# A change to a kernel

A Trainium2 kernel in raw Bass. Each change is traced through the code before it is run; then its result is given, and at the end why.

## The inputs

From the reference program:

~~~python
kernel_name = 'mk_xattn_ffn_d1_seqx_r4_3b887f'
~~~

The reference program's inputs, by name, type and shape:

~~~text
x: float32 [8, 512, 256]
ctx_1024: float32 [8, 1024, 256]
mask_BxS2_bf1: bool [8, 1024]
L0_xattn_Wq: float32 [1024, 256]
L0_xattn_Wkv: float32 [2048, 256]
L0_xattn_Wout: float32 [256, 1024]
L0_xattn_b_out: float32 [256]
L0_ffn_ln1_g: float32 [256]
L0_ffn_ln1_b: float32 [256]
L0_ffn_w1: float32 [1024, 256]
L0_ffn_b1: float32 [1024]
L0_ffn_ln2_g: float32 [1024]
L0_ffn_ln2_b: float32 [1024]
L0_ffn_w2: float32 [256, 1024]
L0_ffn_b2: float32 [256]
~~~

## The kernel

This version passes the check below. Parts that the changes do not touch are left out, as marked.

~~~python
from contextlib import ExitStack
import concourse.bass as bass
from concourse import mybir
ALU = mybir.AluOpType
ACT = mybir.ActivationFunctionType
F32 = mybir.dt.float32
F32R = mybir.dt.float32r
BF16 = mybir.dt.bfloat16
U8 = mybir.dt.uint8
P = 128
B, NQ, NKV, D = 8, 512, 1024, 256
HEADS, DH = 16, 64
QT = NQ // P
DC = D // P
QUAD = 4
PAIR = QUAD // 2
QUADS = HEADS // QUAD
STEPS = B * QUADS
SLOTS = QUAD * QT
KC = NKV // P
NH = NKV // 512
HID = 1024
HC = HID // P
EPS = 1e-5
# ... lines 25 to 42 left out
TILES_IN = [("xn", 0), ("xn", 1), ("ctx", 0), ("ctx", 1), ("ctx", 2), ("ctx", 3)]
RAW = 2
HALVES = 2
CHUNKS = D // DH
KEYS = 256
# ... lines 48 to 60 stand in the diff
    return not isinstance(at[0], int) or 0 <= step(at) + dn < STEPS
def wait(eng, sem, i, per, off):
    if isinstance(i, int) and per * i + off <= 0:
        return
    assert isinstance(i, int) or per + off > 0
# ... lines 66 to 79 left out
    eng.sem_inc(passed, 1)
def wait_for(eng, sem, count):
    if count > 0:
        eng.wait_ge(sem, count)
# ... lines 84 to 90 stand in the diff
    x = (s - lag) % SLOTS
    return (s - lag) // SLOTS, x // QT, x % QT
def run_loop(eng, body):
    for n in range(-1, STEPS + 2):
        body((n // QUADS, n % QUADS))
class Weights:
# ... lines 97 to 102 stand in the diff
    with ExitStack() as ctx:
        sb = lambda name, shape, dt=F32: ctx.enter_context(nc.sbuf_tensor(name, shape, dt))
        sem = lambda name: ctx.enter_context(nc.semaphore(name))
        rows, xn, yrow = sb("n_rows", [P, QT, D]), sb("n_xn", [P, QT, D]), sb("n_y", [P, QT, D])
        xnt = sb("n_xnt", [P, DC, NQ])
        bout, b2_row = sb("n_bout", [P, D]), sb("b2_row", [P, D])
        ident, ones, half = sb("n_ident", [P, P]), sb("n_ones", [P, P]), sb("n_half", [P, QT])
        stats, mv = sb("n_stats", [P, QT, 6]), sb("n_mv", [P, QT, 2])
        var, rstd = sb("n_var", [P, QT]), sb("n_rstd", [P, QT])
        w1_raw, w2_raw = sb("w1_raw", [P, DC * HID]), sb("w2_raw", [P, HC * D])
        above, below = sb("above", [P, HC * D]), sb("below", [P, HC * D])
        abs_part, w_scale, w_mean = sb("abs_part", [P, 2]), sb("w_scale", [P, 2]), weights.scale
        n2_sb, n2_cols = sb("n2_sb", [P, HC]), sb("n2_cols", [P, HC, P])
        b1_raw, b1_scaled, b1_hi = sb("b1_raw", [2, HID]), sb("b1_scaled", [2, HID]), sb("b1_hi", [2, HID], F32R)
        b1_parts, b1_made = sb("b1_parts", [2, HID], F32R), sem("b1_made")
        ps = ctx.enter_context(nc.psum_tensor("n_ps", [P, DC, NQ], F32))
# ... lines 119 to 121 left out
        stat, aggr, vared, rstded = sem("n_stat"), sem("n_aggr"), sem("n_vared"), sem("n_rstd_s")
# ... lines 123 to 126 left out
        with nc.Block() as block:
            @block.sync
            def _(sp):
                sp.dma_start(rows[:], x[0].rearrange("(t p) d -> p t d", p=P)).then_inc(loaded, 16)
# ... lines 131 to 133 left out
                for dst, src in ((b1_raw, b1), (b2_row, b2)):
                    sp.dma_start(dst[:], src.unsqueeze(0).partition_broadcast(dst.shape[0])).then_inc(vec_in, 16)
# ... lines 136 to 138 left out
                for t in range(HALVES):
                    for h in range(HALVES):
                        first = 0 if h == t else DC
                        sp.dma_start(xnT[0, t, :, first:first + DC],
                                     xnt[h * DH:(h + 1) * DH, :, t * TOKENS:(t + 1) * TOKENS]).then_inc(stored, 16)
                sp.wait_ge(b1_made, 1)
                sp.dma_start(b1_kept, b1_parts[:].bitcast(F32)).then_inc(stored, 16)
                sp.wait_ge(stored, 96)
            @block.gpsimd
            def _(pool):
                pool.dma_start(bout[:], b_out.unsqueeze(0).partition_broadcast(P)).then_inc(bias_in, 16)
                pool.memset(half[:], -0.5).then_inc(const, 1)
                pool.memset(ones[:], 1.0).then_inc(const, 1)
                pool.memset(ident[:], 0.0).then_inc(ident0, 1)
# ... lines 153 to 156 left out
                pool.wait_ge(vared, 1)
                pool.tensor_tensor(rstd[:], var[:], half[:], ALU.pow).then_inc(rstded, 1)
# ... lines 159 to 181 left out
            def _(act):
                for w, src, dst in ((1, w2_raw, below), (0, w1_raw, above)):
                    act.wait_ge(w_in[w], 16)
                    act.activation(dst[:], src[:], ACT.Abs, accum_out=abs_part[:, w:w + 1]).then_inc(absed, 1)
# ... lines 186 to 191 left out
                act.activation(xnt[:], ps[:], ACT.Copy).then_inc(copied, 1)
            @block.vector
            def _(dve):
# ... lines 195 to 203 left out
                dve.tensor_scalar(var[:], mv[:, :, 1], EPS, None, ALU.add).then_inc(vared, 1)
                dve.wait_ge(rstded, 1)
# ... lines 206 to 215 left out
                then(dve.tensor_scalar(w_mean[:], sum_ps[:, 0:2], 1.0 / (HID * D), 1e-5, ALU.mult, ALU.max))
                then(dve.reciprocal(w_scale[:], w_mean[:]))
                then(dve.reciprocal(w_mean[:], w_scale[:]))
                for w, src, t in ((1, w2_raw, weights.t2), (0, w1_raw, weights.t1)):
                    scale = w_scale[:, w:w + 1]
                    then(dve.tensor_scalar(above[:], src[:], scale, 0.5, ALU.mult, ALU.is_gt))
                    then(dve.tensor_scalar(below[:], src[:], scale, -0.5, ALU.mult, ALU.is_lt))
                    dve.tensor_tensor(t[:].rearrange("p c n -> p (c n)"), above[:], below[:], ALU.subtract)\
                        .then_inc(ternary, 1)
                    dve.wait_ge(ternary, 2 - w)
                dve.wait_ge(vec_in, 48)
                then(dve.tensor_scalar(b1_scaled[:], b1_raw[:], w_scale[0:2, 0:1], None, ALU.mult))
                then(dve.tensor_copy(b1_hi[:], b1_scaled[:]))
# ... lines 229 to 235 stand in the diff
def main_stage(nc, x, b_out, ctxT, mask, wq, wk, wv, wo, xnT, y, g1, n1, g2, weights, b1_kept, out):
    with ExitStack() as ctx:
        sb = lambda name, shape, dt=F32: ctx.enter_context(nc.sbuf_tensor(name, shape, dt))
        sem = lambda name: ctx.enter_context(nc.semaphore(name))
        raw_w = sb("raw_w", [P, 2, 512])
        wo_hi, wo_lo = (sb(f"wo_{x}", [P, PAIR, D], F32R) for x in ("hi", "lo"))
        v_sb = sb("v_sb", [P, 2, QUAD, KC, DH])
        probs = sb("probs", [P, 2 * QT, NKV])
        pt = sb("pt", [P, QT, 2, NQ])
        unit_raw = sb("unit_raw", [P, 2, 512])
        u_half, u_raw = sb("u_half", [P, NQ]), sb("u_raw", [P, PAIR, NQ])
        u_hi, u_lo = (sb(f"u_{x}", [P, PAIR, NQ], F32R) for x in ("hi", "lo"))
        y_sb = sb("y_sb", [P, QT, D])
        mask_raw = sb("mask_raw", [P, NKV], U8)
        mask_bias = sb("mask_bias", [P, 2, NKV], BF16)
        low = sb("low", [P, SLOTS])
        x_row, x_n, y_row, x_t = (sb(f"x_{n}", [P, D]) for n in ("row", "n", "y", "t"))
# ... lines 253 to 261 stand in the diff
        t_ps = ctx.enter_context(nc.psum_tensor("t_ps", [P, 2, NQ], F32))
        m_ps = ctx.enter_context(nc.psum_tensor("m_ps", [P, HALVES, 512], F32))
        early, late = ExitStack(), ctx.enter_context(ExitStack())
        sbe = lambda name, shape, dt=F32: early.enter_context(nc.sbuf_tensor(name, shape, dt))
        wq_both = sbe("wq_both", [P, HALVES, 2, DC, QUAD * DH], F32R)
        wq_hi, wq_lo = wq_both[:, :, 0], wq_both[:, :, 1]
        xn_hi, xn_lo = (sbe(f"xn_{x}", [P, CHUNKS, TOKENS], F32R) for x in ("hi", "lo"))
        wk_both = sbe("wk_both", [P, HALVES, 2, DC, QUAD * DH], F32R)
        wk_hi, wk_lo = wk_both[:, :, 0], wk_both[:, :, 1]
        raw_in = sbe("raw_in", [P, RAW, 512])
        ctx_hi, ctx_lo = (sbe(f"ctx_{x}", [P, KC // HALVES, CHUNKS, P], F32R) for x in ("hi", "lo"))
        wv_both = sbe("wv_both", [P, HALVES, 2, DC, QUAD * DH], F32R)
        wv_hi, wv_lo = wv_both[:, :, 0], wv_both[:, :, 1]
        q_both = sbe("q_both", [P, 2, PAIR, 2, NQ], F32R)
        q_hi, q_lo = q_both[:, 0], q_both[:, 1]
        k_hi, k_lo = (sbe(f"k_{x}", [P, QUAD, 512], F32R) for x in ("hi", "lo"))
# ... lines 278 to 284 stand in the diff
        out_sb = sbf("out_sb", [P, 2, QT, D])
        gn, gm = sbf("gn", [P, 2, HID]), sbf("gm", [P, 2, HID])
# ... lines 287 to 293 stand in the diff
        x_normed, y_added = sem("x_normed"), sem("y_added")
        tile_stored = sem("tile_stored")
        loaded = {w: sem(f"loaded_{w}") for w in WEIGHTS}
        piece_in = {(kind, m): sem(f"in_{kind}{m}") for kind, m in TILES_IN}
        split = {k: sem(f"split_{k}") for k in PIECES}
        tile_hi = {k: sem(f"tile_hi_{k}") for k in TILES_OF}
        tile_split = {(k, m): sem(f"tile_split_{k}{m}") for k, m in TILES_IN}
# ... lines 301 to 307 left out
        scored, masked, exped = sem("scored"), sem("masked"), sem("exped")
        inverted, normed = sem("inverted"), sem("normed")
        turned, taken = sem("turned"), [sem("taken_act"), sem("taken_dve")]
        pv = sem("pv")
        q_copied = [sem(f"q_copied{m}") for m in range(PAIR)]
        u_half_ready, u_ready = sem("u_half_ready"), sem("u_ready")
        mask_loaded, bias_ready = sem("mask_loaded"), sem("bias_ready")
# ... lines 315 to 325 stand in the diff
            for kind in kinds:
                eng.wait_ge(unit[kind], PER_QUAD[kind] * STEPS)
        def unit_to_evacuate(s):
            if (s - 1) % SLOTS not in UNITS:
# ... lines 330 to 332 left out
        def part(kind, m, k, q):
            if kind == "q":
                return q[:, m, 0].rearrange("p (t n) -> p t n", t=HALVES)
            return k[:, m // 2 * 2:m // 2 * 2 + 2, m % 2 * KEYS:(m % 2 + 1) * KEYS]
        def halves(tile):
            return tile if len(tile.shape) == 3 else tile.rearrange("p (t n) -> p t n", t=HALVES)
        block = ctx.enter_context(nc.Block())
        @block.sync
        def _(sp):
# ... lines 342 to 374 left out
            def load_tile_in(at, kind, m):
# ... lines 376 to 380 left out
                wait_batch(sp, tile_split[before, m0], at, 1, 2 if p >= RAW else 1)
                dst = raw_in[:, p % RAW]
                if kind == "xn" and m == 0:
                    wait_step(sp, tile_stored, at, 16 * 3, 16 * 3)
                if kind == "ctx":
                    sp.dma_start(dst, ctxT[of_batch(b), :, m].rearrange("o p n -> p (o n)")).then_inc(piece_in[kind, m], 16)
# ... lines 387 to 390 left out
            def load_tile(at):
                if valid(at, 1):
# ... lines 393 to 395 left out
                    rows = x.rearrange("b (t p) d -> (b t) p d", p=P)
# ... lines 397 to 403 left out
            def store_tile_of_xn(at):
                if valid(at, 1):
                    b, tile = at[0] + (at[1] + X_AHEAD) // QT, (at[1] + X_AHEAD) % QT
                    t, cols = tile // HALVES, slice(tile % HALVES * P, (tile % HALVES + 1) * P)
                    wait_step(sp, done["x"], at, 1, 2)
                    for h in range(HALVES):
                        first = 0 if h == t else DC
                        sp.dma_start(xnT[of_batch(b), t, :, first:first + DC, cols].rearrange("o p c q -> p (o c) q"),
                                     x_t[h * DH:(h + 1) * DH].rearrange("p (c q) -> p c q", c=DC)).then_inc(tile_stored, 16)
            def double_queries(at, dn, m):
                if not valid(at, dn):
                    return
                wait_step(sp, done["q"], at, PAIR, PAIR * dn + m + 1)
                for t in range(HALVES):
                    own, other = slice(t * DH, (t + 1) * DH), slice((1 - t) * DH, (2 - t) * DH)
                    sp.dma_start(q_both[own, :, m, 1].bitcast(F32), q_both[other, :, m, 0].bitcast(F32))\
# ... lines 420 to 426 stand in the diff
                sp.wait_ge(out_ready, QT * (b + 1))
                sp.dma_start(out[b].rearrange("(t p) d -> p t d", p=P), out_sb[:, b % 2]).then_inc(out_stored[b % 2], 16)
            def start_feed():
                units_are_over(sp, "q")
                for b in range(2):
                    load_y(b)
                units_are_over(sp, "k")
# ... lines 434 to 440 stand in the diff
                    start_feed()
                if step(at) > STEPS:
                    return
                for kind, m in TILES_IN[:RAW]:
# ... lines 445 to 474 left out
            sp.wait_ge(done["o"], 2 * STEPS)
            sp.dma_start(y[B - 1], y_sb[:]).then_inc(y_stored, 16)
            sp.wait_ge(y_stored, 16 * B)
            sp.wait_ge(tile_stored, 16 * 3 * STEPS)
# ... lines 479 to 482 left out
            for v in range(2):
                sp.wait_ge(out_stored[v], 16 * PAIRS)
        def operands(job):
# ... lines 486 to 490 left out
            return raw_w[:, WEIGHTS.index(kind) % 2].rearrange("p (c n) -> p c n", c=DC), hi[:], lo[:]
        def tile_operands(kind, m):
            src = raw_in[:, TILES_IN.index((kind, m)) % RAW]
            if kind == "ctx":
                return src.rearrange("p (c n) -> p c n", c=CHUNKS), ctx_hi[:, m], ctx_lo[:, m]
            return src.rearrange("p (c n) -> p c n", c=DC), xn_hi[:, DC * m:DC * (m + 1)], xn_lo[:, DC * m:DC * (m + 1)]
        def wait_split(eng, at, kind, dn, count):
            wait_step(eng, split[kind], at, 2 * PIECES[kind], count + 2 * PIECES[kind] * dn)
        def wait_tiles(eng, at, kind, dn, count):
            for m in range(count):
                wait_batch(eng, tile_split[kind, m], at, 1, 1 + (at[1] + dn) // QUADS)
        @block.gpsimd
        def _(pool):
            pool.memset(ident[:], 0.0).then_inc(ident0, 1)
            pool.wait_ge(ident0, 1)
# ... lines 506 to 534 stand in the diff
                    if x == 0:
                        units_are_over(pool, "kv")
                    pool.wait_ge(y_in_s[v], 16 * (x // TILES + 1))
                    wait_for(pool, out_ready, x - TILES + 1)
                    pool.tensor_tensor(yb[:, v, t], y_in[:, v, t], shift_row[:], ALU.add).then_inc(yb_ready, 1)
            def round_and_rest(at, kind, dn, m):
# ... lines 541 to 543 left out
                pool.tensor_scalar(hi, src, 1.0, 1.0, ALU.mult, ALU.mult).then_inc(split[kind], 1)
                if not is_first(at):
                    wait_split(pool, at, kind, dn, 2 * m + 1)
                    pool.tensor_tensor(lo, src, hi.bitcast(F32), ALU.subtract).then_inc(split[kind], 1)
# ... lines 548 to 552 left out
            def split_values(at, kind, dn, m):
                wait_step(pool, u_ready, at, QUAD, QUAD * dn + 2 * (m + 1))
                wait_step(pool, u_half_ready, at, QUAD, QUAD * dn + 2 * (m + 1))
                pool.tensor_tensor(u_raw[:, m], u_raw[:, m], u_half[:], ALU.add).then_inc(u_summed, 1)
# ... lines 557 to 560 left out
            def body(at):
                b, q = at
                for s in range(SLOTS):
                    if s in WEIGHT_SPLITS and has_job(at, *WEIGHT_SPLITS[s][:2]):
                        split_weights(at, *WEIGHT_SPLITS[s])
                    if s == 13 and q == QUADS - 1 and valid(at, 1):
                        wait_batch(pool, mask_loaded, at, 16, 32)
                        wait_step(pool, masked, at, SLOTS, 0)
                        pool.tensor_scalar(mask_bias[:, 0], mask_raw[:], -MASKED, MASKED, ALU.mult,
                                           ALU.add).then_inc(bias_ready, 1)
                    if s == 11 and q == 0 and valid(at, 0):
                        wait_step(pool, masked, at, SLOTS, 0)
                        pool.tensor_scalar(mask_bias[:, 1], mask_raw[:], -MASKED, MASKED, ALU.mult,
                                           ALU.add).then_inc(bias_ready, 1)
                    dn, g, j = at_lag(s, 1)
                    if valid(at, dn):
# ... lines 577 to 579 left out
                        pool.tensor_scalar(tile, tile, rinv[:, t:t + 1], 1.0, ALU.mult, ALU.mult).then_inc(normed, 1)
                    todo = unit_to_evacuate(s)
                    if todo and todo[0] in "kq" and valid(at, todo[1]):
                        kind, dn, m = todo
                        wait_step(pool, unit_hi[kind], at, PER_QUAD[kind], PER_QUAD[kind] * dn + m + 1)
                        pool.tensor_tensor(halves(part(kind, m, k_lo, q_lo)), halves(unit_raw[:, RING.index(UNITS[(s - 1) % SLOTS]) % 2]),
                                           halves(part(kind, m, k_hi, q_hi)).bitcast(F32), ALU.subtract)\
                            .then_inc(done[kind], 1)
                    if s in RESTS_BY_GPSIMD and takes_tiles(at) and not is_first(at):
# ... lines 589 to 591 left out
                        pool.tensor_tensor(lo, src, hi.bitcast(F32), ALU.subtract).then_inc(tile_split[kind, m], 1)
                    if s in VALUE_SPLITS and has_job(at, *VALUE_SPLITS[s][:2]):
                        split_values(at, *VALUE_SPLITS[s])
                    if s == X_VAR and valid(at, 1):
                        wait_step(pool, x_vared, at, 1, 2)
                        pool.tensor_tensor(x_rstd[:], x_var[:], half[:], ALU.pow).then_inc(x_rstded, 1)
                    if s == X_ADD and valid(at, 1):
                        if is_first(at):
# ... lines 600 to 607 stand in the diff
        @block.tensor
        def _(pe):
            def in_halves(hi, lo, at_hi, at_lo, out, rows_in, rows_with, start, stop):
                for w, v in ((hi, at_hi), (hi, at_lo), (lo, at_hi)):
                    first, final = start and w is hi and v is at_hi, stop and w is lo
                    for t in range(HALVES):
                        rows = slice(t * DH, (t + 1) * DH)
                        last = pe.matmul(out(t), rows_in(w[rows]), rows_with(v[rows]), start=first, stop=final)
                return last
            def project(kind, m):
                if kind == "k":
                    pair, sub = m // 2, m % 2
                    for c in range(CHUNKS):
                        last = in_halves(wk_hi, wk_lo, ctx_hi, ctx_lo,
                                         lambda t: m_ps[:, t, 0:KEYS].rearrange("p (a k) -> p a k", a=2),
# ... lines 623 to 640 left out
            def transpose_slot(at, dn, g, j):
# ... lines 642 to 645 left out
                for r in range(2):
                    for t in range(QT):
                        for h in range(2):
                            rows = slice(h * DH, (h + 1) * DH)
# ... lines 650 to 654 left out
            def score(at, s):
                g, j = s // QT, s % QT
                wait_step(pe, exped, at, SLOTS, s - 1)
# ... lines 658 to 668 left out
                last.then_inc(scored, 1)
# ... lines 670 to 715 left out
            def body(at):
                for s in range(SLOTS):
# ... lines 718 to 731 left out
                    if s == X_UNIT and valid(at, 1):
                        wait_step(pe, x_normed, at, 1, 2)
                        for c in range(DC):
                            last = pe.transpose(m_ps[:, 1, c * P:(c + 1) * P], x_n[:, c * P:(c + 1) * P], ident[:])
                        last.then_inc(unit["x"], 1)
                    if jv == QT - 1 and valid(at, dv):
                        values(at, dv, gv, turns)
# ... lines 739 to 744 stand in the diff
                        pe.wait_ge(o_copied, PER_QUAD["o"] * STEPS)
                        pe.wait_ge(o_half, PER_QUAD["o"] * STEPS)
# ... lines 747 to 753 stand in the diff
                    if x == 0:
                        pe.wait_ge(taken[0], STEPS * SLOTS)
# ... lines 756 to 778 stand in the diff
                        pe.wait_ge(taken[1], STEPS * SLOTS)
                    pe.wait_ge(g_lo, x + 1)
                    wait_for(pe, out_ready, x)
                    for c in range(HC):
                        pe.matmul(o_ps[:, 0:D], gt_hi[:, x % 2, c], t2[:, c], start=c == 0, stop=False)
                        last = pe.matmul(o_ps[:, 0:D], gt_lo[:, x % 2, c], t2[:, c], start=False, stop=c == HC - 1)
                    last.then_inc(down, 1)
            pe.wait_ge(ident_ready, 1)
            run_loop(pe, body)
            for f in FEED_LATER:
                feed(f)
        @block.scalar
        def _(act):
            def evacuate(at, s, kind, dn, m):
# ... lines 793 to 808 left out
                if kind == "o":
                    act.activation(unit_raw[:, place % 2], m_ps[:, 1], ACT.Copy).then_inc(o_copied, 1)
                else:
                    act.activation(halves(unit_raw[:, place % 2]), m_ps[:, :, 0:KEYS], ACT.Copy,
                                   scale=1.0 if kind == "k" else -DH ** -0.5).then_inc(freed[kind], 1)
            def round_unit(at, s, kind, dn, m):
                wait_step(act, freed[kind], at, PER_QUAD[kind], PER_QUAD[kind] * dn + m + 1)
                act.activation(part(kind, m, k_hi, q_hi), halves(unit_raw[:, RING.index(UNITS[(s - 1) % SLOTS]) % 2]),
                               ACT.Copy).then_inc(unit_hi[kind], 1)
            def round_tile(at, kind, m):
# ... lines 819 to 821 left out
                else:
                    wait_step(act, unit["k"], at, 4, 4 if m >= DC else 3)
                    wait_step(act, unit["v"], at, 4, m + 1)
                src, hi, lo = tile_operands(kind, m)
                act.activation(hi, src, ACT.Copy).then_inc(tile_hi[kind], 1)
            def take_chunk(at, dn, g, j):
                wait_step(act, turned, at, SLOTS, SLOTS * dn + QT * g + j + 1)
                wait_step(act, pv, at, SLOTS, SLOTS * dn + QT * g + j - 3)
                act.activation(pt[:, j, 0], t_ps[:, 0], ACT.Copy).then_inc(taken[0], 1)
            def body(at):
                for s in range(SLOTS):
                    du, gu, ju = at_lag(s, U_LAG)
                    if s == X_UNIT + 1 and valid(at, 1):
                        wait_step(act, unit["x"], at, 1, 2)
                        wait_step(act, tile_stored, at, 16 * 3, 16 * 3)
                        act.activation(x_t[:], m_ps[:, 1, 0:D], ACT.Copy).then_inc(done["x"], 1)
                    if ju == QT - 1 and valid(at, du):
# ... lines 839 to 841 left out
                        act.activation(u_half[own], m_ps[other, 0], ACT.Copy).then_inc(u_half_ready, 1)
# ... lines 843 to 850 left out
                    if valid(at, de):
# ... lines 852 to 855 left out
                        act.activation(probs[:, t % (2 * QT)], s_ps[:, t % 2], ACT.Exp, bias=low[:, t:t + 1],
                                       scale=-1.0, accum_out=rowsum[:, t:t + 1]).then_inc(exped, 1)
                    if todo and todo[0] in "kq" and valid(at, todo[1]):
                        round_unit(at, s, *todo)
                    for kind, m in TILE_SPLITS.get(s, []) if takes_tiles(at) else ():
# ... lines 861 to 882 stand in the diff
                        act.wait_ge(vec_in, 48)
                        units_are_over(act, "k")
                    act.wait_ge(h_turned, x + 1)
                    wait_for(act, h_lo, x - 1)
                    for c in range(DC):
# ... lines 888 to 900 stand in the diff
        @block.vector
        def _(dve):
            def add_output(at, s, dn, m, half):
                n = PER_QUAD["o"] * dn + m
                dst = y_sb[:, 2 * m:2 * m + 2].rearrange("p t d -> p (t d)")
                if half == 0:
# ... lines 907 to 909 left out
                    dve.tensor_tensor(dst, m_ps[:, 0], dst, ALU.add).then_inc(o_half, 1)
                else:
                    wait_step(dve, o_half, at, 2, n + 1)
                    wait_step(dve, o_copied, at, 2, n + 1)
                    dve.tensor_tensor(dst, unit_raw[:, RING.index(UNITS[(s - 1) % SLOTS]) % 2], dst, ALU.add)\
# ... lines 915 to 919 left out
            def body(at):
                for s in range(SLOTS):
                    if is_first(at) and s in WEIGHT_SPLITS and has_job(at, *WEIGHT_SPLITS[s][:2]):
# ... lines 923 to 925 left out
                        dve.tensor_tensor(lo, src, hi.bitcast(F32), ALU.subtract).then_inc(split[kind], 1)
                    du, gu, ju = at_lag(s, U_LAG)
                    if ju == QT - 1 and valid(at, du):
# ... lines 929 to 931 left out
                        dve.tensor_copy(u_raw[own, gu // 2], m_ps[own, 0]).then_inc(u_ready, 1)
# ... lines 933 to 939 left out
                    if valid(at, 0):
                        wait_step(dve, scored, at, SLOTS, s + 1)
# ... lines 942 to 944 left out
                        bias = mask_bias[:, at[1] // 2].rearrange("p (h k) -> p h k", h=NH)
# ... lines 946 to 949 left out
                    if valid(at, de):
                        t = QT * ge + je
                        wait_step(dve, exped, at, SLOTS, SLOTS * de + t + 1)
                        dve.reciprocal(rinv[:, t:t + 1], rowsum[:, t:t + 1]).then_inc(inverted, 1)
                    for rests in (RESTS_BY_VECTOR, RESTS_BY_GPSIMD) if is_first(at) else (RESTS_BY_VECTOR,):
                        if s in rests and takes_tiles(at):
# ... lines 956 to 958 left out
                            dve.tensor_tensor(lo, src, hi.bitcast(F32), ALU.subtract).then_inc(tile_split[kind, m], 1)
# ... lines 960 to 963 left out
                    if s == X_STATS and valid(at, 1):
                        wait_step(dve, x_in, at, 16, 32)
                        dve.bn_stats(x_stats[:], x_row[:]).then_inc(x_stat, 1)
                    if s == X_MEAN and valid(at, 1):
                        wait_step(dve, x_stat, at, 1, 2)
                        dve.bn_aggr(x_mv[:], x_stats[:]).then_inc(x_aggr, 1)
                    if s == X_VAR and valid(at, 1):
                        wait_step(dve, x_aggr, at, 1, 2)
                        dve.tensor_scalar(x_var[:], x_mv[:, 1:2], EPS, None, ALU.add).then_inc(x_vared, 1)
                    if s == X_NORM and valid(at, 1):
                        wait_step(dve, unit["x"], at, 1, 1)
# ... lines 975 to 1053 stand in the diff
def build(nc, x, ctxT, mask, wq, wk, wv, wo, b_out, g1, n1, w1T, b1, g2, n2, w2T, b2, out):
    xnT = nc.dram_tensor("xn_scratch", (B + 1, HALVES, DH, CHUNKS, TOKENS), F32, kind="Internal").ap()
    b1_kept = nc.dram_tensor("b1_scratch", (2, HID), F32, kind="Internal").ap()
    y = nc.dram_tensor("y_scratch", (B + 1, P, QT, D), F32, kind="Internal").ap()
    with ExitStack() as ctx:
        weights = Weights(lambda name, shape, dt=F32: ctx.enter_context(nc.sbuf_tensor(name, shape, dt)))
        first_stage(nc, x, b_out, w1T, w2T, b1, n2, b2, weights, xnT, y, b1_kept)
        main_stage(nc, x, b_out, ctxT, mask, wq, wk, wv, wo, xnT, y, g1, n1, g2, weights, b1_kept, out)
def lay_out(inputs):
    import numpy as np
    get = {k: np.asarray(v) for k, v in inputs.items()}
    inner = HEADS * DH
    cols = QUAD * DH
    def quads(w):
        return np.ascontiguousarray(w.reshape(QUADS, cols, DC, P).transpose(0, 3, 2, 1)).reshape(QUADS, P, DC * cols)
# ... lines 1069 to 1110 left out
~~~

## The check

Each version is built for the chip and then run in the instruction-level simulator with its race detector on. The run must end, and the outputs must be finite and agree with the reference within bounds. A version can fail by a data race, a semaphore race, a deadlock, NaN or inf, wrong values, a read of memory that it has not written, or a refusal by the build. The simulator fills memory that was never written with NaN and refuses most reads of bytes that still belong to an earlier tile. The race detector takes semaphore waits and drains, with what follows from them, as order. Queue order serves between TensorE's matmuls and transposes, except in the row-tile case below; on another engine it does not order a compute instruction's write after an earlier compute instruction's read, whatever the distance. It also counts as data races, when nothing orders them, two engines on one PSUM bank and 32-partition quadrant, reads included; two matmuls from different row tiles of one tiling mode into one bank and quadrant; and two Pool instructions in which different Q7 cores both read or both write the same 16 partitions, the cores being counted from each operand's start partition. A wait on an engine's compute instruction covers its earlier compute instructions. Most reads of SBUF or PSUM bytes last written under another tensor's name are refused, padding included.

## Change 1, to the kernel above

~~~diff
--- before.py
+++ after.py
@@ -48,13 +48,14 @@
 TOKENS = NQ // HALVES
 TILES = 2 * QT
 TILES_ALL = B * QT
-Y_LEAD, Z_LEAD, HN_LEAD, H_LEAD, PARTS_LEAD, YB_LEAD = 5, 4, 3, 2, 1, 3
-STATS_LAG, NORM_LAG, TURN_LAG, DOWN_LAG, OUT_LAG = 1, 2, 3, 4, 5
+Y_LEAD, HN_LEAD, YB_LEAD, H_LEAD = 4, 3, 3, 2
+TURN_LAG, DOWN_LAG, OUT_LAG = 2, 3, 3
 STORE_LAG = 3
 PAIRS = B // 2
-FEED_AT = {(STEPS - 1, 11): -5, (STEPS - 1, 13): -4, (STEPS, 1): -3, (STEPS, 5): -2, (STEPS, 6): -1, (STEPS, 7): 0,
-           (STEPS, 8): 1, (STEPS, 12): 2, (STEPS + 1, 0): 3}
-FEED_LATER = range(4, TILES_ALL + OUT_LAG)
+FEED_AT = {(STEPS - 1, 8): -4, (STEPS - 1, 12): -3, (STEPS, 5): -2, (STEPS, 6): -1, (STEPS, 9): 0,
+           (STEPS, 10): 1, (STEPS + 1, 0): 2}
+FEED_BESIDE_AT = {**{at: f for at, f in FEED_AT.items() if f != 1}, (STEPS, 13): 1}
+FEED_LATER = range(3, TILES_ALL + OUT_LAG)
 def step(at):
     return QUADS * at[0] + at[1]
 def valid(at, dn):
@@ -84,7 +85,7 @@
 def tile_ok(f, lag):
     return 0 <= f - lag < TILES_ALL
 def stats_ok(f):
-    return -Y_LEAD <= f < TILES_ALL + STATS_LAG
+    return -Y_LEAD <= f < TILES_ALL
 def stats_done(f):
     return f + Y_LEAD + 1
 def at_lag(s, lag):
@@ -97,6 +98,7 @@
     def __init__(self, sb):
         self.t1, self.t2 = sb("t1", [P, DC, HID], F32R), sb("t2", [P, HC, D], F32R)
         self.scale = sb("w_mean", [P, 2])
+        self.inv_sq = sb("w2_inv_sq", [P, 1])
         self.two_ones = sb("two_ones", [P, P], F32R)
         self.shift_row = sb("shift_row", [P, D])
 def first_stage(nc, x, b_out, w1T, w2T, b1, n2, b2, weights, xnT, y, b1_kept):
@@ -229,7 +231,9 @@
                 then(dve.tensor_tensor(b1_parts[:], b1_scaled[:], b1_hi[:].bitcast(F32), ALU.subtract))
                 dve.tensor_copy(b1_parts[0:1], b1_hi[0:1].bitcast(F32)).then_inc(b1_made, 1)
                 then(dve.tensor_scalar(weights.two_ones[:], ones[:], 0.0, None, ALU.mult))
-                dve.tensor_copy(weights.two_ones[0:2], ones[0:2])
+                for h in range(HALVES):
+                    dve.tensor_copy(weights.two_ones[h * DH:h * DH + 2], ones[h * DH:h * DH + 2])
+                dve.tensor_tensor(weights.inv_sq[:], w_scale[:, 1:2], w_scale[:, 1:2], ALU.mult)
                 dve.wait_ge(shifted, 1)
                 dve.scalar_tensor_tensor(weights.shift_row[:], n2_ps[:, 0:D], w_mean[:, 1:2], b2_row[:],
                                          ALU.mult, ALU.add)
@@ -253,9 +257,9 @@
         bout, half = sb("bout", [P, D]), sb("half", [P, 1])
         x_stats, x_mv, x_var, x_rstd = sb("x_stats", [P, 6]), sb("x_mv", [P, 2]), sb("x_var", [P, 1]), sb("x_rstd", [P, 1])
         t1, t2, shift_row = weights.t1, weights.t2, weights.shift_row
-        half4, g1_sb, n1_sb = sb("half4", [P, QT]), sb("g1_sb", [P, DC]), sb("n1_sb", [P, DC])
-        g_stats, y_stats, z_stats = sb("g_stats", [P, 2, 2, 6]), sb("y_stats", [P, 2, 6]), sb("z_stats", [P, 2, 6])
-        mv, var, rstd, gbias = sb("f_mv", [P, 2, 3, 2]), sb("f_var", [P, 2, 3]), sb("f_rstd", [P, 2, 3]), sb("gbias", [P, 2])
+        half2, g1_sb, n1_sb = sb("half2", [P, 2]), sb("g1_sb", [P, DC]), sb("n1_sb", [P, DC])
+        g_stats, y_stats = sb("g_stats", [P, 2, 2, 6]), sb("y_stats", [P, 2, 6])
+        mv, var, rstd, neg_mean = sb("f_mv", [P, 2, 2, 2]), sb("f_var", [P, 2, 2]), sb("f_rstd", [P, 4, 2]), sb("neg_mean", [P, 2])
         rowsum, rinv = sb("rowsum", [P, SLOTS]), sb("rinv", [P, SLOTS])
         ident = sb("ident", [P, P])
         s_ps = ctx.enter_context(nc.psum_tensor("s_ps", [P, 2, NH, 512], F32))
@@ -278,7 +282,7 @@
         early.close()
         sbf = lambda name, shape, dt=F32: late.enter_context(nc.sbuf_tensor(name, shape, dt))
         y_in = sbf("y_in", [P, 2, QT, D])
-        z, hn, ht_hi, ht_lo = sbf("z", [P, 2, D]), sbf("hn", [P, 2, D]), sbf("ht_hi", [P, 2, DC, P], F32R), sbf("ht_lo", [P, 2, DC, P], F32R)
+        hn, ht_hi, ht_lo = sbf("hn", [P, 4, D]), sbf("ht_hi", [P, 2, DC, P], F32R), sbf("ht_lo", [P, 2, DC, P], F32R)
         g2_row, ht = sbf("g2_row", [P, HID]), sbf("ht", [P, 4, DC, P])
         b1_parts = sbf("b1_parts_f", [P, HID], F32R)
         act_out, yb = sbf("act_out", [P, 2, HID]), sbf("yb", [P, 2, QT, D])
@@ -287,7 +291,9 @@
         gt_hi, gt_lo = sbf("gt_hi", [P, 2, HC, P], F32R), sbf("gt_lo", [P, 2, HC, P], F32R)
         f_ps = s_ps[:].rearrange("p r h n -> p r (h n)")
         h_ps, o_ps = t_ps[:, 0], t_ps[:, 1]
-        g_ps = m_ps[:].rearrange("p t (c q) -> p (t c) q", q=P)
+        g_ps = m_ps[:].rearrange("p h (c q) -> p h c q", q=DH)
+        def by_token_half(tile):
+            return tile.rearrange("p c (h q) -> p h c q", h=HALVES)
         ident0, ident_ready = sem("ident0"), sem("ident_ready")
         bout_in, half_set, x_in = sem("bout_in"), sem("half_set"), sem("x_in")
         x_stat, x_aggr, x_vared, x_rstded = sem("x_stat"), sem("x_aggr"), sem("x_vared"), sem("x_rstded")
@@ -315,11 +321,11 @@
         y_loaded, y_stored = sem("y_loaded"), sem("y_stored")
         vec_in, y_in_s, b1_in = sem("f_vec_in"), [sem("y_in_s0"), sem("y_in_s1")], sem("b1_in")
         b1_zeroed = sem("b1_zeroed")
-        half4_set, mv_set = sem("half4_set"), sem("mv_set")
-        z_ready, hn_ready, yb_ready = sem("z_ready"), sem("hn_ready"), sem("yb_ready")
+        half2_set, mv_set = sem("half2_set"), sem("mv_set")
+        hn_ready, yb_ready = sem("hn_ready"), sem("yb_ready")
         stat, aggr, vared, rstded = sem("f_stat"), sem("f_aggr"), sem("f_vared"), sem("f_rstded")
         h_turned, h_taken, h_hi, h_lo = sem("h_turned"), sem("h_taken"), sem("h_hi"), sem("h_lo")
-        up, gelued, gbiased = sem("up"), sem("gelued"), sem("gbiased")
+        up, gelued, negated = sem("up"), sem("gelued"), sem("negated")
         gn_ready, gm_ready, g_turned, g_hi, g_lo = (sem(n) for n in ("gn_ready", "gm_ready", "g_turned", "g_hi", "g_lo"))
         down, out_ready, out_stored = sem("down"), sem("out_ready"), [sem("out_stored0"), sem("out_stored1")]
         def units_are_over(eng, kinds):
@@ -420,7 +426,7 @@
                         .then_inc(q_copied[m], 16)
             def load_y(b):
                 if b >= 2:
-                    sp.wait_ge(z_ready, QT * (b - 1))
+                    sp.wait_ge(hn_ready, QT * (b - 1))
                     sp.wait_ge(yb_ready, QT * (b - 1))
                 sp.dma_start(y_in[:, b % 2], y[b]).then_inc(y_in_s[b % 2], 16)
             def store_out(b):
@@ -434,7 +440,8 @@
                 for dst, src in ((g1_sb[:], g1), (n1_sb[:], n1), (g2_row[:], g2.unsqueeze(0).partition_broadcast(P))):
                     sp.dma_start(dst, src).then_inc(vec_in, 16)
                 sp.wait_ge(b1_zeroed, 1)
-                sp.dma_start(b1_parts[0:2].bitcast(F32), b1_kept).then_inc(b1_in, 16)
+                for h in range(HALVES):
+                    sp.dma_start(b1_parts[h * DH:h * DH + 2].bitcast(F32), b1_kept).then_inc(b1_in, 16)
             def body(at):
                 b, q = at
                 if step(at) == STEPS:
@@ -506,29 +513,28 @@
             pool.affine_select(out=ident[:], in_=ident[:], compare_op=ALU.not_equal, fill=1.0, base=0,
                                pattern=[[-1, P]], channel_multiplier=1).then_inc(ident_ready, 1)
             pool.memset(half[:], -0.5).then_inc(half_set, 1)
-            pool.memset(half4[:], -0.5).then_inc(half4_set, 1)
+            pool.memset(half2[:], -0.5).then_inc(half2_set, 1)
             pool.wait_ge(half_set, 1)
             def feed(f):
-                if tile_ok(f, NORM_LAG):
-                    k = f - NORM_LAG + 1
-                    if k == 1:
+                if f == -Y_LEAD:
+                    pool.wait_ge(half2_set, 1)
+                    for kind, m in TILES_IN:
+                        pool.wait_ge(tile_split[kind, m], B)
+                    pool.tensor_scalar(b1_parts[:], mask_raw[:], 0.0, 0.0, ALU.mult, ALU.mult).then_inc(b1_zeroed, 1)
+                if tile_ok(f, 0):
+                    if f == 0:
                         pool.wait_ge(vec_in, 48)
-                    pool.wait_ge(gn_ready, k)
-                    wait_for(pool, g_turned, k - 2)
-                    pool.tensor_tensor(gm[:, (k - 1) % 2], gn[:, (k - 1) % 2], g2_row[:], ALU.mult).then_inc(gm_ready, 1)
-                if stats_ok(f):
-                    if f == -Y_LEAD:
-                        pool.wait_ge(half4_set, 1)
-                        for kind, m in TILES_IN:
-                            pool.wait_ge(tile_split[kind, m], B)
-                        pool.tensor_scalar(b1_parts[:], mask_raw[:], 0.0, 0.0, ALU.mult, ALU.mult).then_inc(b1_zeroed, 1)
-                    pool.wait_ge(vared, stats_done(f))
-                    pool.tensor_tensor(rstd[:, f % 2], var[:, f % 2], half4[:, 0:3], ALU.pow).then_inc(rstded, 1)
-                if tile_ok(f, -PARTS_LEAD):
-                    x = f + PARTS_LEAD
+                    pool.wait_ge(gn_ready, f + 1)
+                    wait_for(pool, g_turned, f - 1)
+                    pool.tensor_tensor(gm[:, f % 2], gn[:, f % 2], g2_row[:], ALU.mult).then_inc(gm_ready, 1)
+                if tile_ok(f, -H_LEAD):
+                    x = f + H_LEAD
                     pool.wait_ge(h_hi, x + 1)
                     pool.tensor_tensor(ht_lo[:, x % 2], ht[:, x % 2], ht_hi[:, x % 2].bitcast(F32),
                                        ALU.subtract).then_inc(h_lo, 1)
+                if stats_ok(f):
+                    pool.wait_ge(vared, stats_done(f))
+                    pool.tensor_tensor(rstd[:, f % 4], var[:, f % 2], half2[:], ALU.pow).then_inc(rstded, 1)
                 if tile_ok(f, -YB_LEAD):
                     x = f + YB_LEAD
                     v, t = x // QT % 2, x % QT
@@ -600,8 +606,8 @@
                             pool.wait_ge(bout_in, 16)
                         wait_step(pool, tile_stored, at, 16 * 3, 16 * 3)
                         pool.tensor_tensor(y_row[:], x_row[:], bout[:], ALU.add).then_inc(y_added, 1)
-                    if (step(at), s) in FEED_AT:
-                        feed(FEED_AT[step(at), s])
+                    if (step(at), s) in FEED_BESIDE_AT:
+                        feed(FEED_BESIDE_AT[step(at), s])
             run_loop(pool, body)
             for f in FEED_LATER:
                 feed(f)
@@ -739,6 +745,23 @@
                     if (step(at), s) in FEED_AT:
                         feed(FEED_AT[step(at), s])
             def feed(f):
+                if tile_ok(f, 0):
+                    if f == 0:
+                        pe.wait_ge(exped, STEPS * SLOTS)
+                        pe.wait_ge(b1_in, 32)
+                    wait_for(pe, gelued, f - 1)
+                    for h in range(HALVES):
+                        rows = slice(h * DH, (h + 1) * DH)
+                        pe.matmul(f_ps[:, f % 2, h * 512:(h + 1) * 512], weights.two_ones[rows],
+                                  b1_parts[rows, h * 512:(h + 1) * 512], start=True, stop=False)
+                    pe.wait_ge(h_lo, f + 1)
+                    for c in range(DC):
+                        for part_of_h in (ht_hi, ht_lo):
+                            for h in range(HALVES):
+                                last = pe.matmul(f_ps[:, f % 2, h * 512:(h + 1) * 512], part_of_h[:, f % 2, c],
+                                                 t1[:, c, h * 512:(h + 1) * 512], start=False,
+                                                 stop=c == DC - 1 and part_of_h is ht_lo)
+                    last.then_inc(up, 1)
                 if tile_ok(f, TURN_LAG):
                     x = f - TURN_LAG
                     if x == 0:
@@ -747,7 +770,9 @@
                     pe.wait_ge(gm_ready, x + 1)
                     wait_for(pe, g_lo, x)
                     for c in range(HC):
-                        last = pe.transpose(g_ps[:, c], gm[:, x % 2, c * P:(c + 1) * P], ident[:])
+                        for h in range(HALVES):
+                            rows = slice(h * DH, (h + 1) * DH)
+                            last = pe.transpose(g_ps[:, h, c], gm[rows, x % 2, c * P:(c + 1) * P], ident[rows, rows])
                     last.then_inc(g_turned, 1)
                 if tile_ok(f, -H_LEAD):
                     x = f + H_LEAD
@@ -756,23 +781,8 @@
                     pe.wait_ge(hn_ready, x + 1)
                     wait_for(pe, h_taken, x)
                     for c in range(DC):
-                        last = pe.transpose(h_ps[:, c * P:(c + 1) * P], hn[:, x % 2, c * P:(c + 1) * P], ident[:])
+                        last = pe.transpose(h_ps[:, c * P:(c + 1) * P], hn[:, x % 4, c * P:(c + 1) * P], ident[:])
                     last.then_inc(h_turned, 1)
-                if tile_ok(f, 0):
-                    if f == 0:
-                        pe.wait_ge(exped, STEPS * SLOTS)
-                        pe.wait_ge(b1_in, 16)
-                    pe.wait_ge(h_lo, f + 1)
-                    wait_for(pe, gelued, f - 1)
-                    for c in range(DC):
-                        for part_of_h in (ht_hi, ht_lo):
-                            for h in range(2):
-                                pe.matmul(f_ps[:, f % 2, h * 512:(h + 1) * 512], part_of_h[:, f % 2, c],
-                                          t1[:, c, h * 512:(h + 1) * 512], start=c == 0 and part_of_h is ht_hi, stop=False)
-                    for h in range(2):
-                        last = pe.matmul(f_ps[:, f % 2, h * 512:(h + 1) * 512], weights.two_ones[:],
-                                         b1_parts[:, h * 512:(h + 1) * 512], start=False, stop=True)
-                    last.then_inc(up, 1)
                 if tile_ok(f, DOWN_LAG):
                     x = f - DOWN_LAG
                     if x == 0:
@@ -861,22 +871,16 @@
                         round_tile(at, kind, m)
                     if burst and valid(at, dt):
                         take_chunk(at, dt, gt, jt)
-                    if (step(at), s) in FEED_AT:
-                        feed(FEED_AT[step(at), s])
+                    if (step(at), s) in FEED_BESIDE_AT:
+                        feed(FEED_BESIDE_AT[step(at), s])
             def feed(f):
-                if tile_ok(f, NORM_LAG):
-                    x = f - NORM_LAG
-                    if x == 0:
-                        act.wait_ge(scored, STEPS * SLOTS)
-                    act.wait_ge(gbiased, x + 1)
-                    wait_for(act, gm_ready, x - 1)
-                    act.activation(gn[:, x % 2], act_out[:, x % 2], ACT.Identity, bias=gbias[:, x % 2:x % 2 + 1],
-                                   scale=rstd[:, (f - 1) % 2, 0:1]).then_inc(gn_ready, 1)
-                if tile_ok(f, TURN_LAG):
-                    x = f - TURN_LAG
-                    act.wait_ge(g_turned, x + 1)
-                    wait_for(act, down, x - 1)
-                    act.activation(gt_hi[:, x % 2], g_ps, ACT.Copy).then_inc(g_hi, 1)
+                if tile_ok(f, 0):
+                    if f == 0:
+                        units_are_over(act, "kv")
+                    wait_for(act, gn_ready, f - 1)
+                    act.wait_ge(up, f + 1)
+                    act.activation(act_out[:, f % 2], f_ps[:, f % 2], ACT.Gelu,
+                                   scale=weights.scale[:, 0:1]).then_inc(gelued, 1)
                 if tile_ok(f, -H_LEAD):
                     x = f + H_LEAD
                     if x == 0:
@@ -888,13 +892,16 @@
                         last = act.activation(ht[:, x % 2, c], h_ps[:, c * P:(c + 1) * P], ACT.Identity,
                                               bias=n1_sb[:, c:c + 1], scale=g1_sb[:, c:c + 1])
                     last.then_inc(h_taken, 1)
+                if tile_ok(f, TURN_LAG):
+                    x = f - TURN_LAG
+                    act.wait_ge(g_turned, x + 1)
+                    wait_for(act, down, x - 1)
+                    act.activation(by_token_half(gt_hi[:, x % 2]), g_ps, ACT.Copy).then_inc(g_hi, 1)
                 if tile_ok(f, 0):
-                    if f == 0:
-                        units_are_over(act, "kv")
-                    wait_for(act, gn_ready, f - 1)
-                    act.wait_ge(up, f + 1)
-                    act.activation(act_out[:, f % 2], f_ps[:, f % 2], ACT.Gelu,
-                                   scale=weights.scale[:, 0:1]).then_inc(gelued, 1)
+                    act.wait_ge(negated, f + 1)
+                    wait_for(act, gm_ready, f - 1)
+                    act.activation(gn[:, f % 2], act_out[:, f % 2], ACT.Identity, bias=neg_mean[:, f % 2:f % 2 + 1],
+                                   scale=1.0).then_inc(gn_ready, 1)
             run_loop(act, body)
             for f in FEED_LATER:
                 feed(f)
@@ -975,79 +982,68 @@
                         wait_step(dve, x_rstded, at, 1, 2)
                         dve.tensor_scalar(x_n[:], x_row[:], x_mv[:, 0:1], x_rstd[:, 0:1],
                                           ALU.subtract, ALU.mult).then_inc(x_normed, 1)
-                    if (step(at), s) in FEED_AT:
-                        feed(FEED_AT[step(at), s])
-            def normalize(dst, rows, f, kind):
-                q = (f - 1) % 2
-                return dve.tensor_scalar(dst, rows, mv[:, q, kind, 0:1], rstd[:, q, kind:kind + 1],
-                                         ALU.subtract, ALU.mult)
+                    if (step(at), s) in FEED_BESIDE_AT:
+                        feed(FEED_BESIDE_AT[step(at), s])
             def feed(f):
                 q = f % 2
                 if f == -Y_LEAD:
                     dve.memset(mv[:], 1.0).then_inc(mv_set, 1)
                     dve.wait_ge(mv_set, 1)
-                if tile_ok(f, OUT_LAG):
-                    x = f - OUT_LAG
-                    v, t = x // QT % 2, x % QT
-                    dve.wait_ge(down, x + 1)
-                    dve.wait_ge(yb_ready, x + 1)
-                    if x == 0:
-                        units_are_over(dve, "v")
-                    if t == 0:
-                        wait_for(dve, out_stored[v], 16 * (x // TILES))
-                    dve.scalar_tensor_tensor(out_sb[:, v, t], o_ps[:, 0:D], weights.scale[:, 1:2], yb[:, v, t],
-                                             ALU.mult, ALU.add).then_inc(out_ready, 1)
-                if stats_ok(f - 1):
-                    dve.wait_ge(rstded, stats_done(f - 1))
-                if tile_ok(f, -Z_LEAD):
-                    x = f + Z_LEAD
-                    if x == 0:
-                        units_are_over(dve, "q")
-                    wait_for(dve, hn_ready, x - 1)
-                    normalize(z[:, x % 2], y_in[:, x // QT % 2, x % QT], f, 1).then_inc(z_ready, 1)
-                if tile_ok(f, -HN_LEAD):
-                    x = f + HN_LEAD
-                    wait_for(dve, h_turned, x - 1)
-                    normalize(hn[:, x % 2], z[:, x % 2], f, 2).then_inc(hn_ready, 1)
-                if tile_ok(f, -PARTS_LEAD):
-                    x = f + PARTS_LEAD
-                    dve.wait_ge(h_taken, x + 1)
-                    wait_for(dve, up, x - 1)
-                    dve.tensor_copy(ht_hi[:, x % 2], ht[:, x % 2]).then_inc(h_hi, 1)
                 if stats_ok(f):
                     if tile_ok(f, -Y_LEAD):
                         x = f + Y_LEAD
                         v = x // QT % 2
                         dve.wait_ge(y_in_s[v], 16 * (x // TILES + 1))
                         last = dve.bn_stats(y_stats[:, q], y_in[:, v, x % QT])
-                    if tile_ok(f, -Z_LEAD):
-                        dve.wait_ge(z_ready, f + Z_LEAD + 1)
-                        last = dve.bn_stats(z_stats[:, q], z[:, (f + Z_LEAD) % 2])
-                    if tile_ok(f, STATS_LAG):
-                        dve.wait_ge(gelued, f - STATS_LAG + 1)
+                    if tile_ok(f, 0):
+                        dve.wait_ge(gelued, f + 1)
                         for h in range(2):
-                            last = dve.bn_stats(g_stats[:, q, h], act_out[:, (f - STATS_LAG) % 2, h * 512:(h + 1) * 512])
+                            last = dve.bn_stats(g_stats[:, q, h], act_out[:, f % 2, h * 512:(h + 1) * 512])
                     last.then_inc(stat, 1)
                     dve.wait_ge(stat, stats_done(f))
-                    if tile_ok(f, STATS_LAG):
+                    if tile_ok(f, 0):
                         last = dve.bn_aggr(mv[:, q, 0], g_stats[:, q])
                     if tile_ok(f, -Y_LEAD):
                         last = dve.bn_aggr(mv[:, q, 1], y_stats[:, q])
-                    if tile_ok(f, -Z_LEAD):
-                        last = dve.bn_aggr(mv[:, q, 2], z_stats[:, q])
                     last.then_inc(aggr, 1)
                     dve.wait_ge(aggr, stats_done(f))
-                    dve.tensor_scalar(var[:, q], mv[:, q, :, 1], EPS, None, ALU.add).then_inc(vared, 1)
+                    wait_for(dve, rstded, stats_done(f - 2))
+                    if tile_ok(f, 0):
+                        wait_for(dve, gn_ready, f - 1)
+                        dve.tensor_scalar(neg_mean[:, q:q + 1], mv[:, q, 0, 0:1], -1.0, None, ALU.mult).then_inc(negated, 1)
+                    dve.tensor_scalar(var[:, q, 0:1], mv[:, q, 0, 1:2], EPS, weights.inv_sq[:, 0:1], ALU.add, ALU.mult)
+                    dve.tensor_scalar(var[:, q, 1:2], mv[:, q, 1, 1:2], 1.0 + EPS, EPS * EPS, ALU.mult,
+                                      ALU.add).then_inc(vared, 1)
                 if tile_ok(f, TURN_LAG):
                     x = f - TURN_LAG
                     dve.wait_ge(g_hi, x + 1)
-                    dve.tensor_tensor(gt_lo[:, x % 2], g_ps, gt_hi[:, x % 2].bitcast(F32),
+                    dve.tensor_tensor(by_token_half(gt_lo[:, x % 2]), g_ps, by_token_half(gt_hi[:, x % 2].bitcast(F32)),
                                       ALU.subtract).then_inc(g_lo, 1)
-                if tile_ok(f, STATS_LAG):
-                    r = (f - STATS_LAG) % 2
-                    dve.wait_ge(rstded, stats_done(f))
-                    dve.scalar_tensor_tensor(gbias[:, r:r + 1], mv[:, q, 0, 0:1], -1.0, rstd[:, q, 0:1],
-                                             ALU.mult, ALU.mult).then_inc(gbiased, 1)
+                if tile_ok(f, -H_LEAD):
+                    x = f + H_LEAD
+                    dve.wait_ge(h_taken, x + 1)
+                    wait_for(dve, up, x - 1)
+                    dve.tensor_copy(ht_hi[:, x % 2], ht[:, x % 2]).then_inc(h_hi, 1)
+                if tile_ok(f, -HN_LEAD):
+                    x = f + HN_LEAD
+                    if x == 0:
+                        units_are_over(dve, "q")
+                    dve.wait_ge(rstded, stats_done(f - 1))
+                    wait_for(dve, h_turned, x - 3)
+                    dve.tensor_scalar(hn[:, x % 4], y_in[:, x // QT % 2, x % QT], mv[:, (f - 1) % 2, 1, 0:1],
+                                      rstd[:, (f - 1) % 4, 1:2], ALU.subtract, ALU.mult).then_inc(hn_ready, 1)
+                if tile_ok(f, OUT_LAG):
+                    x = f - OUT_LAG
+                    v, t = x // QT % 2, x % QT
+                    dve.wait_ge(down, x + 1)
+                    dve.wait_ge(yb_ready, x + 1)
+                    dve.wait_ge(rstded, stats_done(x))
+                    if x == 0:
+                        units_are_over(dve, "v")
+                    if t == 0:
+                        wait_for(dve, out_stored[v], 16 * (x // TILES))
+                    dve.scalar_tensor_tensor(out_sb[:, v, t], o_ps[:, 0:D], rstd[:, x % 4, 0:1], yb[:, v, t],
+                                             ALU.mult, ALU.add).then_inc(out_ready, 1)
             run_loop(dve, body)
             for f in FEED_LATER:
                 feed(f)
~~~

### Trace

1. The diff, in order.
 - Leads, lags and the feed schedule; a separate `FEED_BESIDE_AT` moves f=1 to (STEPS,13) for every engine but TensorE.
 - `stats_ok` loses its lag.
 - New `inv_sq` [P,1]; `two_ones` gets ones at partitions 64-65 as well.
 - `mv`, `var`, `rstd` reshaped (`rstd` has 4 slots); `neg_mean` replaces `gbias`; `z` removed; `hn` has 4 slots.
 - `g_ps` regrouped by token half over the two `m_ps` banks.
 - `load_y` waits on `hn_ready`; `b1_parts` gets two DMAs.
 - Feeds of Pool, PE, ACT and DVE reordered.

2. Arithmetic. Does dropping `z` change the values? z has variance v/(v+e), so the double norm is (y-m)/sqrt(v(1+e)+e²). The new `var[...,1:2]` is v*(1.0+EPS)+EPS*EPS, the same. For the other norm, `inv_sq` is `w_scale[1]` squared with `w_scale` = 1/`w_mean`. Thus ((v+e)*inv_sq)^-0.5 = rstd*w_mean, and the output multiplies `o_ps` by that, replacing the old scale and the old norm scale in `gn`. Values agree.

3. Bias. `two_ones[0:64]` has ones in rows 0,1 and `two_ones[64:128]` in 64,65. `b1_parts` is zeroed whole, then both row pairs arrive by DMA after `b1_zeroed`. PE waits `b1_in` 32, both full increments. Half h adds b1 once to its own 512 columns.

4. Accumulation. Bias matmul h has start=True in bank h of `f_ps[:, f % 2]`, covers 128 partitions x 512 columns, and later matmuls have start=False. Do two row tiles meet in one bank? h=0 uses rows 0-63 and bank 0, h=1 rows 64-127 and bank 1. The matmuls that follow use all 128 rows, another tiling mode, so the stated row-tile conflict does not apply, and the Trainium skill says MATMULs start and complete in program order. This closes on that, though it is a new mixture.

5. Transposes. `gm[rows, ...]` is [64,128] and `ident[rows, rows]` is a 64x64 identity on the same partitions; the output is [128,64]. `g_ps[:, h, c]` with q=64 fills 8*64=512 floats of bank h, so each row tile has its own bank. `by_token_half` of [P,8,128] gives [P,2,8,64], matching `g_ps` in order; it needs three free dimensions, which the 3-D layouts carry. ACT reads first, DVE waits `g_hi`, PE waits `g_lo` x.

6. Late memory, in bytes. `y_in` 0-8192, `hn` 8192-12288 (before: `z` and `hn`, 2048 each), `ht_hi` and `ht_lo` to 16384, `g2_row` and `ht` to 24576, `b1_parts` to 28672 over `raw_in`, `act_out` and `yb` over `ctx`, `out_sb` over `wv`, `gn` and `gm` over `q_both`, `gt` over `k`. `hn` lies over `xn_hi`; its first write follows `units_are_over(dve, "q")`. The removed `act.wait_ge(scored, ...)` guarded `gn`. Is it missed? ACT's `gn` 0 follows gelu 0, which waits `up` 1. PE gave `up` after `exped` STEPS*SLOTS, hence after every score. Covered.

7. Stats slots. f=-4: x=0 writes `mv[0,1]`, `rstd[0]`. f=-3: `hn` x=0 reads `mv[(-4)%2=0]`, `rstd[0,1]` after `rstded` 1. Correct. DVE rewriting `mv[q]` two trips later follows a wait on `stat` for an instruction issued after the `hn` read, so it is ordered. `var[q]` at f waits `rstded` for f-2. `neg_mean` at f waits `gn_ready` f-1, i.e. tile f-2. `rstd` slot x is read by the output at f=x+3 and rewritten at x+4 after `vared` of x+4, which DVE issues later than that output. Ordered. Last output: f=34, tile 31, slot 3, written at f=31.

8. Other buffers. `hn` tile x waits `h_turned` x-3, so tile x-4 is read. `act_out` at f waits `gn_ready` f-1, tile f-2; that `gn` waited `negated`, later than DVE's stats read. `gm` waits `g_turned` f-1. `gn` waits `gm_ready` f-1. `ht_hi` waits `up` x-1, and `ht_lo` inherits this through `h_hi`. `load_y` waits `hn_ready`, which follows the stats of the same tile, and `yb_ready`.

9. Cycle over one middle trip f. PE: up(f) needs `h_lo` tile f (Pool f-2); turn tile f-2 needs `gm` of f-2; h tile f+2 needs `hn` from DVE f-1; down tile f-3 needs `g_lo` from f-1. ACT: gelu, h copy and `g_hi` need PE f only, then `gn` needs `negated` f+1. DVE: stats need gelu f; `negated` precedes any wait on this trip's Pool; `g_hi`, `h_taken`, `up` and `down` all come from ACT/PE f. Pool: `gm` needs `gn` f, `h_lo` needs `h_hi`, `rstd` needs `vared`. Nothing closes a cycle. Tail trips only lose terms.

10. Schedule edges. PE f=1 at slot 10 needs `hn_ready` 4 and `h_taken` 3, both from f=0 at slot 9, and `h_lo` 2 from f=-1. The later side feeds at slot 13 hold nothing back there. DVE f=-4 at (STEPS-1,8) waits for `y_in`, which SP issues once the q units are over, likely before that slot. Pool f=-4 waits every tile split to B, done by the step before the last batch.

11. Pool f=-3 at (STEPS-1,12) waits k and v units. Can PE finish them without Pool's later slots? In a step that takes tiles, `round_tile` waits for `unit["v"]` m+1 and `unit["k"]` 3 or 4, and the next batch's k work follows those splits, so the units fall before the end of such a step, and likely of this one. The UNITS table is left out, so the exact slot cannot be fixed; the printed lines show no hold-up.

12. First stage. `inv_sq` reads `w_scale`, already waited for; its readers are in a later block, as are those of the partition-64 copy. Main small tiles shrink overall (z stats 48 bytes gone); `inv_sq` adds 4 bytes of data to `Weights`, held in both stages. `inv_sq` as a pointer scalar beside an immediate is legal.

13. Weighing. No fault is certain. The riskiest new access is the half-row bias matmul into the bank that full-row matmuls then accumulate in; one bank per row tile and TensorE order close it. The earlier feed slots are the second risk. The forecast is a pass.

Verdict before the run: it passes the check (chance of passing: 74 in 100).

### Result

The version passed the check. It also gave the right result on a Trainium2 chip.

## Why change 1 passed

A near version failed with a data race:

~~~text
RaceCondition: Single-core race (core 0)
WRITE(f_var) without proper synchronization with prior op READ(f_var) which is Pool instruction #1394, but this WRITE is only synchronized with Pool instructions through #1393.
Prior Instruction I-4491 :  PL TensorTensor wait:S[f_vared]>=33 out=[dt.float32@f_rstd_set:[[8, 128], [1, 2]]] in=[dt.float32@f_var_set:[[4, 128], [1, 2]], dt.float32@half2_set:[[2, 128], [1, 2]]] op=AluOpType.pow  update:S[f_rstded]++1
[cut]
~~~

From that version to this one:

~~~diff
--- before.py
+++ after.py
@@ -1008,4 +1008,5 @@
                     last.then_inc(aggr, 1)
                     dve.wait_ge(aggr, stats_done(f))
+                    wait_for(dve, rstded, stats_done(f - 2))
                     if tile_ok(f, 0):
                         wait_for(dve, gn_ready, f - 1)
~~~

The narrow place is the two-slot `var`. Pool reads `var[:, f % 2]` in its `pow`, and DVE rewrites that slot two trips later. The line that keeps this ordered is `wait_for(dve, rstded, stats_done(f - 2))`, placed before both `var` writes.

The near version lacks only that line. Its message names a Pool read of `f_var` after `f_vared` reached 33. `stats_done(f)` is f+5, so that read belongs to f=28, and the write that conflicts with it is at f=30.

Earlier trips were covered by `dve.wait_ge(rstded, stats_done(f - 1))` in the `hn` block. That block needs f+3 below 32, so f=28 is its last trip, and there it waits only for 32. The output block asks for 31 at f=29, and at f=30 it asks for 32, after the `var` writes.

The other chain into f=30 runs through `gelued`, `up` and `h_lo` for tile 30. Pool issues that `h_lo` at f=28, just before the `pow`. This likely is why the message says synchronized through #1393 and not #1394.

The added line waits for 33 at f=30 and 34 at f=31. The rule, that a write needs order after another engine's earlier read, comes from the message and the stated check.

The trace in hindsight. The forecast was right. Step 7 holds the deciding point, "`var[q]` at f waits `rstded` for f-2", but it does not test the tail, where the `hn` block's wait has ended and this line alone orders the rewrite. Step 13 ranks other risks first.

Step 9 is false in "gelu, h copy and `g_hi` need PE f only". The h copy also has `wait_for(act, h_lo, x - 1)`, a count of f+1 that Pool reaches at trip f-2. Gelu also has `wait_for(act, gn_ready, f - 1)`, from ACT trip f-2. `g_hi` also has `wait_for(act, down, x - 1)`, from PE trip f-1. All are older trips, so no cycle follows.

Step 11 rested on the left-out UNITS table, and step 10 on unprinted unit timing. The pass settles both for deadlock. The simulator and the chip run also settle step 4's mixed row-tile accumulation for this kernel.

To carry over. When a wait sits inside a block guarded by a lead such as `tile_ok(f, -HN_LEAD)`, check the last trips of a two-slot buffer such as `var`, where the guard has ended but the slot is still rewritten.
